# A change to a kernel

A Trainium2 kernel in Tile for eight cores. Each change is traced through the code before it is run; then its result is given, and at the end why.

## The kernel

This version passes the check below.

~~~python
import numpy as np
import ml_dtypes
import concourse.bass as bass
from concourse import mybir
from concourse.libnrt import get_dma_mask_from_physical, logical_to_physical_core_id, PhysicalAddress
BF = mybir.dt.bfloat16
F32 = mybir.dt.float32
ALU = mybir.AluOpType
ACTF = mybir.ActivationFunctionType
AX = mybir.AxisListType
NT = 16
H = 16
CHUNKS = [(0, 512), (512, 768), (768, 1024)]
def input_shard_spec():
    return {"L0_attn_x": (("core_a", "core_b"), None, None)}
def _tables():
    bf = ml_dtypes.bfloat16
    ident = np.eye(128, dtype=np.float32)
    J = np.zeros((128, 128), np.float32)
    for s in range(4):
        for d in range(16):
            for a in range(2):
                J[32 * s + 16 * a + d, 32 * s + d] = 1.0
                J[32 * s + 16 * a + d, 32 * s + 16 + d] = 1.0
    const = np.concatenate([ident, J], axis=1).astype(bf)
    inv = 1.0 / 10000.0 ** (np.arange(0, 16, 2, dtype=np.float32) / 16)
    rope = np.zeros((2, 128, 2048), np.float32)
    mask = np.zeros((2, 128, 64), np.float32)
    for p in range(2):
        pos = np.zeros(2048)
        for j in range(NT):
            i = 64 * j + np.arange(64)
            pos[128 * j:128 * j + 64] = 2 * i + p
            pos[128 * j + 64:128 * j + 128] = 2 * i + 1 - p
        ang = pos[None, :].astype(np.float32) * np.repeat(inv, 2)[:, None]
        for s in range(4):
            rope[p, 32 * s:32 * s + 16] = np.cos(ang)
            rope[p, 32 * s + 16:32 * s + 32] = np.sin(ang)
        c = np.arange(64)[None, :]
        r = np.arange(64)[:, None]
        mask[p, :64] = r <= c
        mask[p, 64:] = (r <= c) if p == 1 else (r < c)
    sel = np.zeros((8, 8, 128), np.float32)
    for e in range(8):
        sel[e, e] = 1.0
    return const, rope.astype(bf), mask.astype(bf), sel.astype(bf)
def kernel(tc, ins, outs):
    nc = tc.nc
    const_np, rope_np, mask_np, sel_np = _tables()
    const_d = nc.inline_tensor(const_np, name="const_tab")
    rope_d = nc.inline_tensor(rope_np, name="rope_tab")
    mask_d = nc.inline_tensor(mask_np, name="mask_tab")
    sel_d = nc.inline_tensor(sel_np.reshape(8, 1024), name="sel_tab")
    x = ins["L0_attn_x"]
    out = outs[0]
    sb = tc.sbuf_pool(name="sb", bufs=1)
    wk_pool = tc.sbuf_pool(name="wk", bufs=2)
    p_pool = tc.sbuf_pool(name="pp", bufs=5)
    ps_s = tc.psum_pool(name="ps_s", bufs=3)
    ps_acc = tc.psum_pool(name="ps_acc", bufs=1)
    ps_m = tc.psum_pool(name="ps_m", bufs=1)
    with sb as sb, wk_pool as wk, p_pool as pp, ps_s as ps_s, ps_acc as ps_acc, ps_m as ps_m:
        _body(tc, nc, ins, out, x, const_d, rope_d, mask_d, sel_d, sb, wk, pp, ps_s, ps_acc, ps_m)
def _body(tc, nc, ins, out, x, const_d, rope_d, mask_d, sel_d, sb, wk, pp, ps_s, ps_acc, ps_m):
    V, A, G, T, S = nc.vector, nc.scalar, nc.gpsimd, nc.tensor, nc.sync
    const = sb.tile([128, 256], BF, name="const")
    ident = const[:, 0:128]
    Jm = const[:, 128:256]
    rope = sb.tile([128, 2048], BF, name="rope")
    mask = sb.tile([128, 64], BF, name="mask")
    sel = sb.tile([8, 1024], BF, name="sel")
    xt = sb.tile([128, NT, 256], BF, name="xt")
    xh = sb.tile([128, NT, 256], BF, name="xh")
    XT = sb.tile([128, 2, 2048], BF, name="XT")
    KT = [sb.tile([128, 2048], BF, name=f"KT{g}") for g in range(4)]
    QT = [sb.tile([128, 1024], BF, name=f"QT{g}") for g in range(4)]
    VP = sb.tile([128, NT, H, 32], BF, name="VP")
    xres = sb.tile([128, 8, 256], BF, name="xres")
    bo_b = sb.tile([128, 256], BF, name="bo_b")
    wq = sb.tile([128, 2, 256], BF, name="wq")
    wkk = sb.tile([128, 2, 256], BF, name="wkk")
    wv = sb.tile([128, 2, 256], BF, name="wv")
    wo = sb.tile([128, 2, 256], BF, name="wo")
    WqT = sb.tile([128, 2, 4, 4, 32], BF, name="WqT")
    WkT = sb.tile([128, 2, 4, 4, 32], BF, name="WkT")
    WvT = sb.tile([128, 2, 256], BF, name="WvT")
    WoT = sb.tile([128, 2, 256], BF, name="WoT")
    w1 = sb.tile([128, 2, 8, 128], BF, name="w1")
    w2 = sb.tile([128, 8, 256], BF, name="w2")
    b1r = sb.tile([8, 128], BF, name="b1r")
    b1 = sb.tile([128, 8], F32, name="b1")
    b2 = sb.tile([8, 256], BF, name="b2")
    rc = sb.tile([8, 2, 256], BF, name="rc")
    WRT = sb.tile([128, 2, 2, 8], BF, name="WRT")
    stat = sb.tile([128, NT, 6], F32, name="stat")
    mv = sb.tile([128, NT, 2], F32, name="mv")
    vp1 = sb.tile([128, NT], F32, name="vp1")
    rstd = sb.tile([128, NT], F32, name="rstd")
    expm = sb.tile([128, 16], F32, name="expm")
    mine = sb.tile([128, 8, 256], BF, name="mine")
    land = sb.tile([128, 8, 8, 256], BF, name="land")
    res1 = sb.tile([128, 8, 256], F32, name="res1")
    gT = sb.tile([8, 1024], BF, name="gT")
    hiT = sb.tile([128, 2, 1024], BF, name="hiT")
    OTS = {q0: [sb.tile([128, q1 - q0], BF, name=f"OT{q0}_{g}") for g in range(4)] for q0, q1 in CHUNKS}
    hs = sb.tile([128, 8, 1024], BF, name="hs")
    p_sp = S.partition_id() % 2
    xv = x[0].rearrange("(j i two) d -> two i j d", two=2, i=64)
    for m in range(4):
        js = slice(4 * m, 4 * m + 4)
        S.dma_start(out=xt[0:64, js, :], in_=xv[bass.ds(p_sp, 1), :, js, :])
        S.dma_start(out=xt[64:128, js, :], in_=xv[bass.ds(1 - p_sp, 1), :, js, :])
        if m == 0:
            S.dma_start(out=rope[:, 0:1024], in_=rope_d[bass.ds(p_sp, 1), :, 0:1024])
        if m == 1:
            S.dma_start(out=mask[:], in_=mask_d[bass.ds(p_sp, 1), :, :])
            S.dma_start(out=rope[:, 1024:2048], in_=rope_d[bass.ds(p_sp, 1), :, 1024:2048])
    xr = x[0].rearrange("(t i two) d -> two i t d", two=2, i=128)
    S.dma_start(out=xres[:], in_=xr[bass.ds(p_sp, 1), :, :, :])
    A.dma_start(out=const[:], in_=const_d[:, :])
    A.dma_start(out=wkk[:], in_=ins["L0_attn_Wk"].rearrange("(h o) i -> o h i", h=2))
    A.dma_start(out=wq[:], in_=ins["L0_attn_Wq"].rearrange("(h o) i -> o h i", h=2))
    A.dma_start(out=wv[:], in_=ins["L0_attn_Wv"].rearrange("(h o) i -> o h i", h=2))
    G.dma_start(out=wo[:], in_=ins["L0_attn_Wo"].rearrange("(h o) i -> o h i", h=2))
    for kf in range(2):
        G.dma_start(out=w1[:, kf], in_=ins["L0_ffn_w1"].rearrange("e (k i) h -> k i e h", k=2)[kf])
    G.dma_start(out=w2[:], in_=ins["L0_ffn_w2"].rearrange("e h d -> h e d"))
    G.dma_start(out=sel[:], in_=sel_d[:, :])
    G.dma_start(out=b1r[:], in_=ins["L0_ffn_b1"][:, :])
    G.dma_start(out=b2[:], in_=ins["L0_ffn_b2"][:, :])
    G.dma_start(out=rc[:, 0, :], in_=ins["L0_ffn_w_route"][:, :])
    G.dma_start(out=rc[:, 1, :], in_=ins["L0_ffn_centroids"][:, :])
    G.dma_start(out=bo_b[:], in_=ins["L0_attn_bo"][None, :].broadcast_to([128, 256]))
    ebase = sb.tile([128, 1], F32, name="ebase")
    G.memset(ebase[:], float(np.e))
    G.memset(expm[:, 0:8], -0.5)
    G.memset(expm[:, 8:16], 0.5)
    G.memset(VP[:, :, :, 16:32], 0.0)
    G.memset(land[:].bitcast(F32), 0.0)
    G.memset(VP[:, :, :, 16:17], 1.0)
    half = [ps_m.tile([128, 2, 256], F32, name="m")]
    turn = [0]
    def mtile(shape, dt=F32):
        ap = half[0][0:shape[0], turn[0], :]
        turn[0] ^= 1
        if dt == BF:
            ap = ap.bitcast(BF)
        n = int(np.prod(shape[1:]))
        ap = ap[:, 0:n]
        if len(shape) == 3:
            return ap.rearrange("p (a b) -> p a b", a=shape[1])
        if len(shape) == 4:
            return ap.rearrange("p (a b c) -> p a b c", a=shape[1], b=shape[2])
        return ap
    def stile(shape, dt=F32):
        return ps_s.tile(shape, dt, name="s", tag="s")
    def prep_qk(w, WT, big):
        pt = big([128, 2, 256], BF)
        for kf in range(2):
            for oh in range(2):
                T.transpose(pt[:, kf, 128 * oh:128 * oh + 128], w[:, oh, 128 * kf:128 * kf + 128], ident)
        src = pt[:].rearrange("p k (h d) -> p (k h) d", d=16)
        dst = WT[:].rearrange("p k g s c -> p (k g s) c")
        A.copy(dst[:, :, 0:16], src)
        A.mul(dst[:, :, 16:32:2], src[:, :, 1:16:2], -1.0)
        A.copy(dst[:, :, 17:32:2], src[:, :, 0:16:2])
    def prep_plain(w, WT, big):
        pt = big([128, 2, 256], BF)
        for kf in range(2):
            for oh in range(2):
                T.transpose(pt[:, kf, 128 * oh:128 * oh + 128], w[:, oh, 128 * kf:128 * kf + 128], ident)
        V.tensor_copy(WT[:], pt[:])
    def ln_stats(m):
        js = slice(4 * m, 4 * m + 4)
        for j in range(4 * m, 4 * m + 4):
            V.bn_stats(stat[:, j, :], xt[:, j, :])
            V.bn_aggr(mv[:, j, :], stat[:, j, :])
        V.tensor_scalar_add(vp1[:, js], mv[:, js, 1], 1e-5)
        G.tensor_tensor(rstd[:, js], vp1[:, js], expm[:, 0:4], ALU.pow)
    def ln_norm(m):
        for j in range(4 * m, 4 * m + 4):
            V.tensor_scalar(xh[:, j, :], xt[:, j, :], mv[:, j, 0:1], rstd[:, j:j + 1], ALU.subtract, ALU.mult)
    def ln_T(m, h, big, eng):
        pt = big([128, 2, 2, 128], BF)
        for jj in range(2):
            for kf in range(2):
                T.transpose(pt[:, kf, jj, :], xh[:, 4 * m + 2 * h + jj, 128 * kf:128 * kf + 128], ident)
        c0 = 512 * m + 256 * h
        evac(eng, XT[:, :, c0:c0 + 256], pt[:].rearrange("p k j t -> p k (j t)"))
    def evac(eng, dst, src):
        if eng == "a":
            A.copy(dst, src)
        else:
            V.tensor_copy(dst, src)
    def k_proj(g, c0, w, big):
        cs = slice(c0, c0 + w)
        ps = big([128, w])
        for kf in range(2):
            T.matmul(ps[:], WkT[:, kf, g].rearrange("p s c -> p (s c)"), XT[:, kf, cs], start=kf == 0, stop=kf == 1)
        V.tensor_tensor(KT[g][:, cs], ps[:], rope[:, cs], ALU.mult)
    def q_proj(g, c0, w, big, eng):
        js = slice(c0 // 64, (c0 + w) // 64)
        ps = big([128, w])
        xo = XT[:].rearrange("p k (j t) -> p k j t", t=128)
        for kf in range(2):
            T.matmul(ps[:], WqT[:, kf, g].rearrange("p s c -> p (s c)"), xo[:, kf, js, 0:64], start=kf == 0, stop=kf == 1)
        km = wk.tile([128, w], BF, name="qm", tag=f"qm{w}")
        ro = rope[:].rearrange("p (j t) -> p j t", t=128)[:, js, 0:64]
        V.tensor_tensor(km[:].rearrange("p (j t) -> p j t", t=64), ps[:].rearrange("p (j t) -> p j t", t=64), ro, ALU.mult)
        yield
        ps2 = big([128, w])
        T.matmul(ps2[:], Jm, km[:], start=True, stop=True)
        evac(eng, QT[g][:, c0:c0 + w], ps2[:])
    def v_proj(j, big):
        ps = big([128, 256])
        for kf in range(2):
            T.matmul(ps[:], XT[:, kf, 128 * j:128 * j + 128], WvT[:, kf, :], start=kf == 0, stop=kf == 1)
        V.tensor_copy(VP[:, j, :, 0:16], ps[:].rearrange("p (h d) -> p h d", d=16))
    def run(gen):
        for _ in gen:
            pass
    def bank_units(q0, q1):
        pieces = []
        for j in range(q1 // 64):
            qs = max(q0, 64 * j)
            pieces.append((j, qs, q1 - qs))
        units, used = [], []
        for pc in pieces:
            for i, u in enumerate(units):
                if used[i] + pc[2] <= 512:
                    u.append((pc, used[i]))
                    used[i] += pc[2]
                    break
            else:
                units.append([(pc, 0)])
                used.append(pc[2])
        return list(zip(units, used))
    acc_cur = {}
    def emit_S(q):
        (q0, q1), g, unit, used = q["chunk"], q["g"], q["unit"], q["used"]
        for j, qs, w in [u[0] for u in unit]:
            ensure(f"K{g}_{j // 4}")
        for m in range(q0 // 256, q1 // 256):
            ensure(f"Q{g}_{m}")
        tiles = [stile([128, 2, 512]) for _ in range(2)]
        for (j, qs, w), off in unit:
            for s in range(4):
                T.matmul(tiles[s // 2][:, s % 2, off:off + w], KT[g][32 * s:32 * s + 32, 128 * j:128 * j + 128],
                         QT[g][32 * s:32 * s + 32, qs:qs + w], start=True, stop=True)
        P = pp.tile([128, 4, 512], BF, name="P")
        q["P"] = P
        for t in range(2):
            A.activation(P[:, 2 * t:2 * t + 2, 0:used], tiles[t][:, :, 0:used], ACTF.Exp, scale=1.0 / 16.0)
        for (j, qs, w), off in unit:
            if 64 * j >= q0:
                G.tensor_tensor(P[:, :, off:off + 64], P[:, :, off:off + 64],
                                mask[:].unsqueeze(1).broadcast_to([128, 4, 64]), ALU.mult)
    def emit_PV(q):
        (q0, q1), g, unit = q["chunk"], q["g"], q["unit"]
        for j, qs, w in [u[0] for u in unit]:
            ensure(f"V{j // 4}")
        if q["first"]:
            acc_cur["t"] = ps_acc.tile([128, 512], F32, name="acc")
        acc = acc_cur["t"]
        n = len(unit)
        for i, ((j, qs, w), off) in enumerate(unit):
            for s in range(4):
                T.matmul(acc[32 * s:32 * s + 32, qs - q0:qs - q0 + w], VP[:, j, 4 * g + s, :],
                         q["P"][:, s, off:off + w], start=q["first"] and i == 0,
                         stop=q["last"] and i == n - 1)
        if q["last"]:
            V.tensor_copy(OTS[q0][g][:, 0:q1 - q0], acc[:, 0:q1 - q0])
            if g == 3:
                done.add(f"O{q0}")
    def tok_tail(t, o, big, OT):
        pt = big([128, 4, 128], BF)
        for g in range(4):
            T.transpose(pt[:, g, :], OT[g][:, o:o + 128], ident)
        pv = pt[:].rearrange("p g (s c) -> p (g s) c", c=32)
        rec = wk.tile([128, 16, 1], F32, name="rec")
        V.reciprocal(rec[:], pv[:, :, 16:17])
        an = wk.tile([128, 16, 16], BF, name="an")
        V.tensor_tensor(an[:], pv[:, :, 0:16], rec[:].broadcast_to([128, 16, 16]), ALU.mult)
        yield
        pt2 = big([128, 2, 128], BF)
        anf = an[:].rearrange("p h d -> p (h d)")
        for kf in range(2):
            T.transpose(pt2[:, kf, :], anf[:, 128 * kf:128 * kf + 128], ident)
        aT = wk.tile([128, 2, 128], BF, name="aT")
        V.tensor_copy(aT[:], pt2[:])
        yield
        po = big([128, 256])
        for kf in range(2):
            T.matmul(po[:], aT[:, kf, :], WoT[:, kf, :], start=kf == 0, stop=kf == 1)
        x1 = res1[:, t, :]
        V.tensor_tensor(x1, po[:], x1, ALU.add)
        st2 = wk.tile([128, 6], F32, name="st2")
        mv2 = wk.tile([128, 2], F32, name="mv2")
        V.bn_stats(st2[:], x1)
        V.bn_aggr(mv2[:], st2[:])
        pin = wk.tile([128, 2], F32, name="pin")
        V.tensor_scalar_add(pin[:, 0:1], mv2[:, 1:2], 1e-5)
        V.tensor_scalar_max(pin[:, 1:2], mv2[:, 1:2], 0.0)
        pw = wk.tile([128, 2], F32, name="pw")
        G.tensor_tensor(pw[:], pin[:], expm[:, 7:9], ALU.pow)
        yield
        xh32 = wk.tile([128, 256], F32, name="xh32")
        V.tensor_scalar(xh32[:], x1, mv2[:, 0:1], pw[:, 0:1], ALU.subtract, ALU.mult)
        hl = wk.tile([128, 2, 256], BF, name="hl")
        G.tensor_copy(hl[:, 0, :], xh32[:])
        G.tensor_tensor(hl[:, 1, :], xh32[:], hl[:, 0, :], ALU.subtract)
        ninv = wk.tile([128, 1], F32, name="ninv")
        V.tensor_scalar(ninv[:], pw[:, 0:1], pw[:, 1:2], 16.0, ALU.mult, ALU.mult)
        V.tensor_scalar_max(ninv[:], ninv[:], 1e-12)
        V.reciprocal(ninv[:], ninv[:])
        yield
        pt3 = big([128, 2, 2, 128], BF)
        for hl_i in range(2):
            for kf in range(2):
                T.transpose(pt3[:, hl_i, kf, :], hl[:, hl_i, 128 * kf:128 * kf + 128], ident)
        loT = wk.tile([128, 2, 128], BF, name="loT")
        V.tensor_copy(hiT[:, :, 128 * t:128 * t + 128], pt3[:, 0])
        V.tensor_copy(loT[:], pt3[:, 1])
        yield
        pr = big([128, 16])
        for i in range(4):
            lt = hiT[:, i % 2, 128 * t:128 * t + 128] if i < 2 else loT[:, i % 2, :]
            T.matmul(pr[:], lt, WRT[:, i % 2].rearrange("p a e -> p (a e)"), start=i == 0, stop=i == 3)
        prs = wk.tile([128, 16], F32, name="prs")
        V.tensor_copy(prs[:], pr[:])
        lg = wk.tile([128, 8], F32, name="lg")
        V.scalar_tensor_tensor(lg[:], prs[:, 8:16], ninv[:], prs[:, 0:8], ALU.mult, ALU.add)
        mx = wk.tile([128, 8], F32, name="mx")
        V.max(mx[:], lg[:])
        dl = wk.tile([128, 1], F32, name="dl")
        V.tensor_tensor(dl[:], mx[:, 1:2], mx[:, 0:1], ALU.subtract)
        ed = wk.tile([128, 1], F32, name="ed")
        G.tensor_tensor(ed[:], ebase[:], dl[:], ALU.pow)
        yield
        ge = wk.tile([128, 2, 8], F32, name="ge")
        om = wk.tile([128, 1], F32, name="om")
        V.tensor_scalar(om[:], ed[:], -1.0, 1.0, ALU.mult, ALU.add)
        V.tensor_scalar(ge[:, 0, :], lg[:], mx[:, 0:1], om[:], ALU.is_ge, ALU.mult)
        V.tensor_scalar(ge[:, 1, :], lg[:], mx[:, 1:2], ed[:], ALU.is_ge, ALU.mult)
        V.tensor_tensor(ge[:, 0, :], ge[:, 0, :], ge[:, 1, :], ALU.add)
        sm = wk.tile([128, 1], F32, name="sm")
        V.tensor_reduce(sm[:], ge[:, 0, :], AX.X, ALU.add)
        V.reciprocal(sm[:], sm[:])
        gb = wk.tile([128, 8], BF, name="gb")
        V.tensor_scalar(gb[:], ge[:, 0, :], sm[:], None, ALU.mult)
        pg = big([8, 128], BF)
        T.transpose(pg[:], gb[:], ident)
        V.tensor_copy(gT[:, 128 * t:128 * t + 128], pg[:])
        yield
    def ffn_up(c0, w, big):
        for e in range(8):
            ph = big([128, 1024])
            for b0 in range(0, w, 512):
                n = min(512, w - b0)
                for kf in range(2):
                    T.matmul(ph[:, b0:b0 + n], w1[:, kf, e, :], hiT[:, kf, c0 + b0:c0 + b0 + n], start=kf == 0, stop=kf == 1)
            A.activation(hs[:, e, c0:c0 + w], ph[:, 0:w], ACTF.Gelu, bias=b1[:, e:e + 1])
    def gate_mul(e, c0, w, big):
        cs = slice(c0, c0 + w)
        pgb = big([128, w])
        T.matmul(pgb[:], sel[:, 128 * e:128 * e + 128], gT[:, cs], start=True, stop=True)
        V.tensor_tensor(hs[:, e, cs], hs[:, e, cs], pgb[:], ALU.mult)
    def ffn_down(t, big):
        ts = slice(128 * t, 128 * t + 128)
        po = big([128, 256])
        for e in range(8):
            T.matmul(po[:], hs[:, e, ts], w2[:, e, :], start=e == 0, stop=False)
        T.matmul(po[:], gT[:, ts], b2[:, :], start=False, stop=True)
        V.tensor_tensor(mine[:, t, :], po[:], res1[:, t, :], ALU.add)
        yield
    done = set()
    tasks = []
    def add(name, gen, deps=()):
        tasks.append((name, gen, deps))
    def step_task(tk):
        try:
            next(tk[1])
        except StopIteration:
            tasks.remove(tk)
            done.add(tk[0])
    def bg_step(n, skip=0):
        ready = [tk for tk in tasks if all(d in done for d in tk[2])]
        for tk in ready[skip:skip + n]:
            step_task(tk)
    def ensure(name):
        while name not in done:
            tk = [t for t in tasks if t[0] == name]
            if not tk:
                raise RuntimeError(name)
            for d in tk[0][2]:
                ensure(d)
            step_task(tk[0])
    def seq(*fns):
        for f in fns:
            r = f()
            if r is not None:
                yield from r
            yield
    def ln_task(m):
        for j in range(4 * m, 4 * m + 4):
            V.bn_stats(stat[:, j, :], xt[:, j, :])
            V.bn_aggr(mv[:, j, :], stat[:, j, :])
            if j % 2:
                yield
        js = slice(4 * m, 4 * m + 4)
        V.tensor_scalar_add(vp1[:, js], mv[:, js, 1], 1e-5)
        G.tensor_tensor(rstd[:, js], vp1[:, js], expm[:, 0:4], ALU.pow)
        yield
        ln_norm(m)
        yield
        ln_T(m, 0, mtile, "v")
        yield
        ln_T(m, 1, mtile, "v")
        yield
    def k_task(g, m):
        for h in range(2):
            k_proj(g, 512 * m + 256 * h, 256, mtile)
            yield
    def q_task(g, m):
        yield from q_proj(g, 256 * m, 256, mtile, "v")
        yield
    def v_task(m):
        for j in range(4 * m, 4 * m + 4):
            v_proj(j, mtile)
            yield
    def prep_task():
        for t in range(0, 8, 2):
            G.tensor_tensor(res1[:, t:t + 2, :], xres[:, t:t + 2, :], bo_b[:].unsqueeze(1).broadcast_to([128, 2, 256]), ALU.add)
        prep_plain(wo, WoT, mtile)
        yield
        pb = mtile([128, 8], BF)
        T.transpose(pb[:], b1r[:], ident[0:8, 0:8])
        V.tensor_copy(b1[:], pb[:])
        yield
        sq = wk.tile([8, 256], F32, name="sq")
        V.tensor_tensor(sq[:], rc[:, 1, :], rc[:, 1, :], ALU.mult)
        ss = wk.tile([8, 1], F32, name="ss")
        V.tensor_reduce(ss[:], sq[:], AX.X, ALU.add)
        G.tensor_tensor(ss[:], ss[:], expm[0:8, 8:9], ALU.pow)
        V.tensor_scalar_max(ss[:], ss[:], 1e-12)
        V.reciprocal(ss[:], ss[:])
        V.tensor_scalar(rc[:, 1, :], rc[:, 1, :], ss[:], None, ALU.mult)
        yield
        pw_ = mtile([128, 2, 2, 8], BF)
        for kf in range(2):
            for a in range(2):
                T.transpose(pw_[:, kf, a, :], rc[:, a, 128 * kf:128 * kf + 128], ident[0:8, 0:8])
        V.tensor_copy(WRT[:], pw_[:])
        yield
    def tail_task(q0, t, big):
        yield from tok_tail(t, 128 * t - q0, big, OTS[q0])
    def gate_task(e, c0, w):
        for b0 in range(c0, c0 + w, 256):
            gate_mul(e, b0, 256, mtile)
            yield
    def down_task(t):
        yield from ffn_down(t, mtile)
        yield
    quads = []
    for ch in CHUNKS:
        us = bank_units(*ch)
        for g in range(4):
            for i, (u, used) in enumerate(us):
                quads.append(dict(chunk=ch, g=g, unit=u, used=used, first=i == 0, last=i == len(us) - 1))
    with tc.manual_schedule():
        for m in range(2):
            ln_stats(m)
        prep_qk(wkk, WkT, stile)
        prep_qk(wq, WqT, stile)
        prep_plain(wv, WvT, stile)
        for m in range(2):
            ln_norm(m)
            for h in range(2):
                ln_T(m, h, stile, "a")
        done.update(["L0", "L1", "K0_0", "K0_1", "Q0_0", "Q0_1"])
        k_proj(0, 0, 512, stile)
        qg = q_proj(0, 0, 512, stile, "a")
        next(qg)
        k_proj(0, 512, 512, stile)
        run(qg)
        add("V0", v_task(0))
        for g in range(1, 4):
            for m in range(2):
                add(f"Q{g}_{m}", q_task(g, m))
                add(f"K{g}_{m}", k_task(g, m))
                if g == 1 and m == 0:
                    add("V1", v_task(1))
        add("L2", ln_task(2))
        add("prep", prep_task())
        for m in (2, 3):
            if m == 3:
                add("L3", ln_task(3), ["L2"])
            add(f"V{m}", v_task(m), [f"L{m}"])
            for g in range(4):
                add(f"K{g}_{m}", k_task(g, m), [f"L{m}"])
                add(f"Q{g}_{m}", q_task(g, m), [f"L{m}"])
        for q0, q1 in CHUNKS[:-1]:
            for t in range(q0 // 128, q1 // 128):
                add(f"T{t}", tail_task(q0, t, mtile), [f"O{q0}", "prep"])
        for e in range(8):
            add(f"G{e}", gate_task(e, 0, 768), ["UP"])
        for t in range(6):
            add(f"D{t}", down_task(t), [f"G{e}" for e in range(8)])
        pend = []
        for q in quads:
            if "UP" not in done and all(f"T{t}" in done for t in range(6)):
                ffn_up(0, 768, stile)
                done.add("UP")
            emit_S(q)
            bg_step(2)
            if len(pend) == 2:
                emit_PV(pend.pop(0))
            bg_step(1)
            pend.append(q)
        for q in pend:
            emit_PV(q)
        for t in (6, 7):
            add(f"T{t}", tail_task(768, t, stile), ["O768", "prep"])
        ensure("T6")
        ensure("T7")
        if "UP" not in done:
            for t in range(6):
                ensure(f"T{t}")
            ffn_up(0, 768, stile)
            done.add("UP")
        ffn_up(768, 256, stile)
        while tasks:
            bg_step(2)
        for e in range(8):
            gate_mul(e, 768, 256, stile)
        for t in (6, 7):
            run(ffn_down(t, stile))
    with tc.collective(replica_groups=[list(range(8))], shared_outs=[land[:]], sems=1) as cc:
        for arm in tc.SwitchCoreId([mybir.EngineType.Pool]):
            r = arm.logical % 8
            base = arm.logical - r
            phys0 = logical_to_physical_core_id(base, arm.node_id_4)
            dst = PhysicalAddress.from_phys(phys0, node_id=arm.node_id_4)
            cc.remote_dma(land[:, r], mine[:], remote_sem=cc.sems[0], pid=dst.pnc, routing_id=dst.rid,
                          dma_engine_mask=get_dma_mask_from_physical(int(arm) % 128, phys0))
            if r == 0:
                n = 0
                for k in range(8):
                    ph = logical_to_physical_core_id(base + k, arm.node_id_4)
                    n += bin(get_dma_mask_from_physical(ph, phys0)).count("1")
                cc.wait_inc(cc.sems[0], n, acquire=[land[:]])
    for r in range(8):
        ov = out[r // 2].rearrange("(t i two) d -> two i t d", i=128, two=2)[r % 2]
        eng = S if r % 2 else A
        eng.dma_start(out=ov, in_=land[:, r])
~~~

## The check

Each version is built for the chip and then run in the instruction-level simulator with its race detector on. The run must end, and the outputs must be finite and agree with the reference within bounds. A version can fail by a data race, a semaphore race, a deadlock, NaN or inf, wrong values, a read of memory that it has not written, or a refusal by the build. The simulator fills memory that was never written with NaN and refuses most reads of bytes that still belong to an earlier tile. Tile gives a tile its slot at its first write; tiles of one tag take their slots in the order in which the code first writes them, while other ready work may be reordered; a deadlock over slots is found when the kernel is built. The race detector takes semaphore waits and drains, with what follows from them, as order. Queue order serves between TensorE's matmuls and transposes, except in the row-tile case below; on another engine it does not order a compute instruction's write after an earlier compute instruction's read, whatever the distance. It also counts as data races, when nothing orders them, two engines on one PSUM bank and 32-partition quadrant, reads included; two matmuls from different row tiles of one tiling mode into one bank and quadrant; and two Pool instructions in which different Q7 cores both read or both write the same 16 partitions, the cores being counted from each operand's start partition. A wait on an engine's compute instruction covers its earlier compute instructions. Most reads of SBUF or PSUM bytes last written under another tensor's name are refused, padding included.

## Change 1, to the kernel above

~~~diff
--- before.py
+++ after.py
@@ -54,7 +54,7 @@
     x = ins["L0_attn_x"]
     out = outs[0]
     sb = tc.sbuf_pool(name="sb", bufs=1)
-    wk_pool = tc.sbuf_pool(name="wk", bufs=2)
+    wk_pool = tc.sbuf_pool(name="wk", bufs=3)
     p_pool = tc.sbuf_pool(name="pp", bufs=5)
     ps_s = tc.psum_pool(name="ps_s", bufs=3)
     ps_acc = tc.psum_pool(name="ps_acc", bufs=1)
@@ -70,7 +70,7 @@
     mask = sb.tile([128, 64], BF, name="mask")
     sel = sb.tile([8, 1024], BF, name="sel")
     xt = sb.tile([128, NT, 256], BF, name="xt")
-    xh = sb.tile([128, NT, 256], BF, name="xh")
+    xh = [sb.tile([128, 4, 256], BF, name=f"xh{i}") for i in range(2)]
     XT = sb.tile([128, 2, 2048], BF, name="XT")
     KT = [sb.tile([128, 2048], BF, name=f"KT{g}") for g in range(4)]
     QT = [sb.tile([128, 1024], BF, name=f"QT{g}") for g in range(4)]
@@ -104,40 +104,42 @@
     hiT = sb.tile([128, 2, 1024], BF, name="hiT")
     OTS = {q0: [sb.tile([128, q1 - q0], BF, name=f"OT{q0}_{g}") for g in range(4)] for q0, q1 in CHUNKS}
     hs = sb.tile([128, 8, 1024], BF, name="hs")
+    A.dma_start(out=const[:], in_=const_d[:, :])
+    A.dma_start(out=wkk[:], in_=ins["L0_attn_Wk"].rearrange("(h o) i -> o h i", h=2))
+    A.dma_start(out=wq[:], in_=ins["L0_attn_Wq"].rearrange("(h o) i -> o h i", h=2))
     p_sp = S.partition_id() % 2
     xv = x[0].rearrange("(j i two) d -> two i j d", two=2, i=64)
-    for m in range(4):
+    xr = x[0].rearrange("(t i two) d -> two i t d", two=2, i=128)
+    def load_x(m):
         js = slice(4 * m, 4 * m + 4)
         S.dma_start(out=xt[0:64, js, :], in_=xv[bass.ds(p_sp, 1), :, js, :])
         S.dma_start(out=xt[64:128, js, :], in_=xv[bass.ds(1 - p_sp, 1), :, js, :])
-        if m == 0:
-            S.dma_start(out=rope[:, 0:1024], in_=rope_d[bass.ds(p_sp, 1), :, 0:1024])
-        if m == 1:
-            S.dma_start(out=mask[:], in_=mask_d[bass.ds(p_sp, 1), :, :])
-            S.dma_start(out=rope[:, 1024:2048], in_=rope_d[bass.ds(p_sp, 1), :, 1024:2048])
-    xr = x[0].rearrange("(t i two) d -> two i t d", two=2, i=128)
+    load_x(0)
+    S.dma_start(out=rope[:, 0:512], in_=rope_d[bass.ds(p_sp, 1), :, 0:512])
+    load_x(1)
+    S.dma_start(out=rope[:, 512:1024], in_=rope_d[bass.ds(p_sp, 1), :, 512:1024])
+    S.dma_start(out=wv[:], in_=ins["L0_attn_Wv"].rearrange("(h o) i -> o h i", h=2))
+    S.dma_start(out=mask[:], in_=mask_d[bass.ds(p_sp, 1), :, :])
+    load_x(2)
+    S.dma_start(out=rope[:, 1024:2048], in_=rope_d[bass.ds(p_sp, 1), :, 1024:2048])
+    load_x(3)
     S.dma_start(out=xres[:], in_=xr[bass.ds(p_sp, 1), :, :, :])
-    A.dma_start(out=const[:], in_=const_d[:, :])
-    A.dma_start(out=wkk[:], in_=ins["L0_attn_Wk"].rearrange("(h o) i -> o h i", h=2))
-    A.dma_start(out=wq[:], in_=ins["L0_attn_Wq"].rearrange("(h o) i -> o h i", h=2))
-    A.dma_start(out=wv[:], in_=ins["L0_attn_Wv"].rearrange("(h o) i -> o h i", h=2))
-    G.dma_start(out=wo[:], in_=ins["L0_attn_Wo"].rearrange("(h o) i -> o h i", h=2))
+    S.dma_start(out=wo[:], in_=ins["L0_attn_Wo"].rearrange("(h o) i -> o h i", h=2))
     for kf in range(2):
-        G.dma_start(out=w1[:, kf], in_=ins["L0_ffn_w1"].rearrange("e (k i) h -> k i e h", k=2)[kf])
-    G.dma_start(out=w2[:], in_=ins["L0_ffn_w2"].rearrange("e h d -> h e d"))
-    G.dma_start(out=sel[:], in_=sel_d[:, :])
-    G.dma_start(out=b1r[:], in_=ins["L0_ffn_b1"][:, :])
-    G.dma_start(out=b2[:], in_=ins["L0_ffn_b2"][:, :])
-    G.dma_start(out=rc[:, 0, :], in_=ins["L0_ffn_w_route"][:, :])
-    G.dma_start(out=rc[:, 1, :], in_=ins["L0_ffn_centroids"][:, :])
-    G.dma_start(out=bo_b[:], in_=ins["L0_attn_bo"][None, :].broadcast_to([128, 256]))
+        S.dma_start(out=w1[:, kf], in_=ins["L0_ffn_w1"].rearrange("e (k i) h -> k i e h", k=2)[kf])
+    S.dma_start(out=w2[:], in_=ins["L0_ffn_w2"].rearrange("e h d -> h e d"))
+    S.dma_start(out=bo_b[:], in_=ins["L0_attn_bo"][None, :].broadcast_to([128, 256]))
+    S.dma_start(out=sel[:], in_=sel_d[:, :])
+    S.dma_start(out=b1r[:], in_=ins["L0_ffn_b1"][:, :])
+    S.dma_start(out=b2[:], in_=ins["L0_ffn_b2"][:, :])
+    S.dma_start(out=rc[:, 0, :], in_=ins["L0_ffn_w_route"][:, :])
+    S.dma_start(out=rc[:, 1, :], in_=ins["L0_ffn_centroids"][:, :])
     ebase = sb.tile([128, 1], F32, name="ebase")
     G.memset(ebase[:], float(np.e))
     G.memset(expm[:, 0:8], -0.5)
     G.memset(expm[:, 8:16], 0.5)
-    G.memset(VP[:, :, :, 16:32], 0.0)
-    G.memset(land[:].bitcast(F32), 0.0)
-    G.memset(VP[:, :, :, 16:17], 1.0)
+    dumi = sb.tile([128, 1], F32, name="dumi")
+    A.activation(dumi[:], expm[:, 0:1], ACTF.Exp)
     half = [ps_m.tile([128, 2, 256], F32, name="m")]
     turn = [0]
     def mtile(shape, dt=F32):
@@ -179,12 +181,12 @@
         G.tensor_tensor(rstd[:, js], vp1[:, js], expm[:, 0:4], ALU.pow)
     def ln_norm(m):
         for j in range(4 * m, 4 * m + 4):
-            V.tensor_scalar(xh[:, j, :], xt[:, j, :], mv[:, j, 0:1], rstd[:, j:j + 1], ALU.subtract, ALU.mult)
+            V.tensor_scalar(xh[m % 2][:, j % 4, :], xt[:, j, :], mv[:, j, 0:1], rstd[:, j:j + 1], ALU.subtract, ALU.mult)
     def ln_T(m, h, big, eng):
         pt = big([128, 2, 2, 128], BF)
         for jj in range(2):
             for kf in range(2):
-                T.transpose(pt[:, kf, jj, :], xh[:, 4 * m + 2 * h + jj, 128 * kf:128 * kf + 128], ident)
+                T.transpose(pt[:, kf, jj, :], xh[m % 2][:, 2 * h + jj, 128 * kf:128 * kf + 128], ident)
         c0 = 512 * m + 256 * h
         evac(eng, XT[:, :, c0:c0 + 256], pt[:].rearrange("p k j t -> p k (j t)"))
     def evac(eng, dst, src):
@@ -204,7 +206,7 @@
         xo = XT[:].rearrange("p k (j t) -> p k j t", t=128)
         for kf in range(2):
             T.matmul(ps[:], WqT[:, kf, g].rearrange("p s c -> p (s c)"), xo[:, kf, js, 0:64], start=kf == 0, stop=kf == 1)
-        km = wk.tile([128, w], BF, name="qm", tag=f"qm{w}")
+        km = wk.tile([128, w], BF, name="qm", tag=f"qm{w}", bufs=3 if w == 256 else 1)
         ro = rope[:].rearrange("p (j t) -> p j t", t=128)[:, js, 0:64]
         V.tensor_tensor(km[:].rearrange("p (j t) -> p j t", t=64), ps[:].rearrange("p (j t) -> p j t", t=64), ro, ALU.mult)
         yield
@@ -251,8 +253,10 @@
         q["P"] = P
         for t in range(2):
             A.activation(P[:, 2 * t:2 * t + 2, 0:used], tiles[t][:, :, 0:used], ACTF.Exp, scale=1.0 / 16.0)
-        for (j, qs, w), off in unit:
-            if 64 * j >= q0:
+    def emit_mask(q):
+        P = q["P"]
+        for (j, qs, w), off in q["unit"]:
+            if 64 * j >= q["chunk"][0]:
                 G.tensor_tensor(P[:, :, off:off + 64], P[:, :, off:off + 64],
                                 mask[:].unsqueeze(1).broadcast_to([128, 4, 64]), ALU.mult)
     def emit_PV(q):
@@ -303,7 +307,7 @@
         V.tensor_scalar_max(pin[:, 1:2], mv2[:, 1:2], 0.0)
         pw = wk.tile([128, 2], F32, name="pw")
         G.tensor_tensor(pw[:], pin[:], expm[:, 7:9], ALU.pow)
-        yield
+        yield 3
         xh32 = wk.tile([128, 256], F32, name="xh32")
         V.tensor_scalar(xh32[:], x1, mv2[:, 0:1], pw[:, 0:1], ALU.subtract, ALU.mult)
         hl = wk.tile([128, 2, 256], BF, name="hl")
@@ -313,7 +317,7 @@
         V.tensor_scalar(ninv[:], pw[:, 0:1], pw[:, 1:2], 16.0, ALU.mult, ALU.mult)
         V.tensor_scalar_max(ninv[:], ninv[:], 1e-12)
         V.reciprocal(ninv[:], ninv[:])
-        yield
+        yield 3
         pt3 = big([128, 2, 2, 128], BF)
         for hl_i in range(2):
             for kf in range(2):
@@ -336,7 +340,7 @@
         V.tensor_tensor(dl[:], mx[:, 1:2], mx[:, 0:1], ALU.subtract)
         ed = wk.tile([128, 1], F32, name="ed")
         G.tensor_tensor(ed[:], ebase[:], dl[:], ALU.pow)
-        yield
+        yield 3
         ge = wk.tile([128, 2, 8], F32, name="ge")
         om = wk.tile([128, 1], F32, name="om")
         V.tensor_scalar(om[:], ed[:], -1.0, 1.0, ALU.mult, ALU.add)
@@ -377,16 +381,19 @@
     tasks = []
     def add(name, gen, deps=()):
         tasks.append((name, gen, deps))
+    clock = [0]
+    hold = {}
     def step_task(tk):
         try:
-            next(tk[1])
+            hold[tk[0]] = clock[0] + (next(tk[1]) or 1)
         except StopIteration:
             tasks.remove(tk)
             done.add(tk[0])
-    def bg_step(n, skip=0):
-        ready = [tk for tk in tasks if all(d in done for d in tk[2])]
-        for tk in ready[skip:skip + n]:
-            step_task(tk)
+    def bg_step(n):
+        for tk in list(tasks):
+            if n and all(d in done for d in tk[2]) and hold.get(tk[0], 0) <= clock[0]:
+                step_task(tk)
+                n -= 1
     def ensure(name):
         while name not in done:
             tk = [t for t in tasks if t[0] == name]
@@ -410,7 +417,7 @@
         js = slice(4 * m, 4 * m + 4)
         V.tensor_scalar_add(vp1[:, js], mv[:, js, 1], 1e-5)
         G.tensor_tensor(rstd[:, js], vp1[:, js], expm[:, 0:4], ALU.pow)
-        yield
+        yield 3
         ln_norm(m)
         yield
         ln_T(m, 0, mtile, "v")
@@ -428,20 +435,30 @@
         for j in range(4 * m, 4 * m + 4):
             v_proj(j, mtile)
             yield
+    def vset_task():
+        for m in range(1, 4):
+            G.memset(VP[:, 4 * m:4 * m + 4, :, 16:32], 0.0)
+            G.memset(VP[:, 4 * m:4 * m + 4, :, 16:17], 1.0)
+            yield
+        for r in range(8):
+            G.memset(land[:, r].bitcast(F32), 0.0)
+            yield 2
     def prep_task():
-        for t in range(0, 8, 2):
-            G.tensor_tensor(res1[:, t:t + 2, :], xres[:, t:t + 2, :], bo_b[:].unsqueeze(1).broadcast_to([128, 2, 256]), ALU.add)
+        for t in range(8):
+            G.tensor_tensor(res1[:, t, :], xres[:, t, :], bo_b[:], ALU.add)
+            yield
         prep_plain(wo, WoT, mtile)
         yield
         pb = mtile([128, 8], BF)
         T.transpose(pb[:], b1r[:], ident[0:8, 0:8])
         V.tensor_copy(b1[:], pb[:])
         yield
-        sq = wk.tile([8, 256], F32, name="sq")
+        sq = wk.tile([8, 256], F32, name="sq", bufs=1)
         V.tensor_tensor(sq[:], rc[:, 1, :], rc[:, 1, :], ALU.mult)
         ss = wk.tile([8, 1], F32, name="ss")
         V.tensor_reduce(ss[:], sq[:], AX.X, ALU.add)
         G.tensor_tensor(ss[:], ss[:], expm[0:8, 8:9], ALU.pow)
+        yield 3
         V.tensor_scalar_max(ss[:], ss[:], 1e-12)
         V.reciprocal(ss[:], ss[:])
         V.tensor_scalar(rc[:, 1, :], rc[:, 1, :], ss[:], None, ALU.mult)
@@ -470,9 +487,10 @@
     with tc.manual_schedule():
         for m in range(2):
             ln_stats(m)
+        G.memset(VP[:, 0:4, :, 16:32], 0.0)
+        G.memset(VP[:, 0:4, :, 16:17], 1.0)
         prep_qk(wkk, WkT, stile)
         prep_qk(wq, WqT, stile)
-        prep_plain(wv, WvT, stile)
         for m in range(2):
             ln_norm(m)
             for h in range(2):
@@ -481,8 +499,10 @@
         k_proj(0, 0, 512, stile)
         qg = q_proj(0, 0, 512, stile, "a")
         next(qg)
+        prep_plain(wv, WvT, stile)
         k_proj(0, 512, 512, stile)
         run(qg)
+        add("VS", vset_task())
         add("V0", v_task(0))
         for g in range(1, 4):
             for m in range(2):
@@ -501,24 +521,28 @@
                 add(f"Q{g}_{m}", q_task(g, m), [f"L{m}"])
         for q0, q1 in CHUNKS[:-1]:
             for t in range(q0 // 128, q1 // 128):
-                add(f"T{t}", tail_task(q0, t, mtile), [f"O{q0}", "prep"])
+                add(f"T{t}", tail_task(q0, t, mtile), [f"O{q0}", "prep"] + ([f"T{t - 2}"] if t >= 2 else []))
         for e in range(8):
             add(f"G{e}", gate_task(e, 0, 768), ["UP"])
         for t in range(6):
             add(f"D{t}", down_task(t), [f"G{e}" for e in range(8)])
-        pend = []
-        for q in quads:
+        n = len(quads)
+        for i, q in enumerate(quads):
+            clock[0] += 1
             if "UP" not in done and all(f"T{t}" in done for t in range(6)):
                 ffn_up(0, 768, stile)
                 done.add("UP")
             emit_S(q)
+            if i >= 2:
+                emit_mask(quads[i - 2])
             bg_step(2)
-            if len(pend) == 2:
-                emit_PV(pend.pop(0))
+            if i >= 3:
+                emit_PV(quads[i - 3])
             bg_step(1)
-            pend.append(q)
-        for q in pend:
-            emit_PV(q)
+        for i in (n - 2, n - 1):
+            emit_mask(quads[i])
+        for i in (n - 3, n - 2, n - 1):
+            emit_PV(quads[i])
         for t in (6, 7):
             add(f"T{t}", tail_task(768, t, stile), ["O768", "prep"])
         ensure("T6")
@@ -530,6 +554,7 @@
             done.add("UP")
         ffn_up(768, 256, stile)
         while tasks:
+            clock[0] += 1
             bg_step(2)
         for e in range(8):
             gate_mul(e, 768, 256, stile)
~~~

### Trace

1. The hunks in order.
 - `wk` goes from 2 to 3 slots per tag.
 - `xh` becomes two tiles of [128, 4, 256].
 - The loads are reordered and leave the GpSimd queue for sync, and `rope` arrives in three pieces.
 - The `VP` and `land` memsets leave the head, and `dumi` is a new activation output.
 - `ln_norm` and `ln_T` index `xh[m % 2]`.
 - `qm512` gets 1 slot and `qm256` gets 3.
 - The mask becomes `emit_mask`.
 - Some yields carry 3, and `hold`/`clock` throttle `bg_step`.
 - `vset_task` is new, `prep_task` is split, and `prep_plain(wv…)` moves.
 - `T{t}` depends on `T{t-2}`, and PV lags three quads instead of two.

2. Space. `xh` falls from 8192 to 4096 bytes.
 - One slot of every tail tag, with `ss`, padded to 32 bytes, is about 4192 bytes, so a third slot adds that. `sq` drops from 2048 to 1024, `qm256` rises from 1024 to 1536, and `qm512` falls from 2048 to 1024.
 - The net change is about −1.4 KB. The total is near 206.4 KB against about 208 KiB, so it fits by more than 5 KiB.
 - PSUM is untouched: 6 + 1 + 1 banks.

3. DMA engines. The Trainium skill's DMA page says a cast during DMA needs GpSimd's queue. Do the moved loads cast?
 - The passing code already loads `xt`, `xres`, `wq`, `wkk` and `wv` into bf16 tiles from sync or scalar, so those inputs are bf16.
 - The dtypes of `Wo`, the FFN tensors and `bo` are not printed. Nothing shown makes them differ, so a small doubt stays.
 - The const tables are bf16 by `astype(bf)`. Every load precedes its readers in code.
 - `q_proj(0, 0, 512)` reads `rope` columns of j = 0..7, that is 0..1023. Both pieces are already issued by then.

4. `xh` reuse. `ln_norm(2)` overwrites `xh[0]`, whose m = 0 transposes stand earlier in code. L3 depends on L2, and `xh[1]` was read by m = 1. Tile tracks these as write-after-read. `4*m + 2*h + jj` modulo 4 is `2*h + jj`, so the index is right.

5. Is `VP[..., 16:32]` set before PV reads it? `ensure(f"V{j // 4}")` does not name VS.
 - VS heads the task list. Trip 0 (clock 1): VS m=1, V0, then Q1_0. Trip 1: VS m=2. Trip 2: VS m=3.
 - The first `emit_PV` is at i = 3, after that trip's `bg_step(2)`. All three memset pairs are issued by then, and j 0..3 are set before the preps. The read order is therefore safe, and Tile adds the waits.

6. `land`. VS clears r = 0 at clock 4, then every second clock, and r = 7 at clock 18. It ends at clock 20, long before the collective, which names `land` in `shared_outs`. Eight slices cover the whole tile.

7. The mask. `emit_mask(quads[i-2])` is at trip i, and PV of that quad is at trip i+1. The end loop masks n−2 and n−1 before the last three PVs, and n−3 was masked at the last trip. At `emit_S(i)`, P tiles i−3..i are live: 4 of 5 slots.

8. `qm256` slots, with 20 + 24 + 32 = 76 quads.
 - Trip 4 starts Q1_1, trip 5's `ensure` completes it, and the same trip starts Q2_0.
 - Trip 6 finishes Q2_0's second part and starts Q2_1. Trip 20's `ensure` runs L2 and Q0_2 to the end with no other Q open. At trip 26 Q1_2 is finished, then Q2_2 starts.
 - At most one or two tiles are open, below 3. `qm512` has one use.

9. The tails, run by hand.
 - `prep` ends at clock 32. T0 and T1 start at 33, wait behind the m = 3 tasks, and end at 53 and 54. T2 and T3 run 53 to 67, and T4 and T5 start at 66 and 67.
 - T4 does step 6 at clock 75 and yields 3, so it is held to 78. T5 does step 6 at 76 and is held to 79.
 - The loop ends at clock 76, so T4 and T5 still owe step 7, with `lg`, `mx` and `ed` live.

10. Then `ensure("T6")` and `ensure("T7")` run before T4's step 7 is written. Does this deadlock on slots?
 - `lg` of T4 and T5 hold two of three slots. T6 takes the third, and all its readers are issued inside `ensure("T6")` before T7 starts.
 - Slots come from a free pool, so T7's `lg` takes the one T6 releases. The same holds for `mx` and `ed`.
 - With two slots T6 would have been stuck, so the third is needed. A strict rotation would instead send T7's `lg` to T4's slot, whose readers come later: a cycle. Allocation at first write from free slots avoids it.
 - `ge`, `om` and `gb` are written in the order T6, T7, T4, T5, each consumed in its own step.

11. After that, `ensure(f"T{t}")` finishes T4 and T5 and the 768-column `ffn_up` runs. `while tasks` advances `clock`, so no hold lasts for ever. G and D have UP done, so the loop ends. `bg_step` iterates over a copy, and each step removes only its own task.

12. Scratch in `half`: each PSUM piece is filled and copied out within one step, so interleaving tasks between yields leaves no live half. `q_proj` takes `ps2` after its yield, with `ps` already read.

13. New operands. `dumi` reads `expm[:, 0:1]` after its memset. `res1[:, t, :]` on Pool takes three SBUF operands starting at partition 0. `prep_plain(wv…)` writes `WvT` before V0's first step. `ss` crosses a yield but has a single user. `rc` is scaled before the `WRT` transposes.

14. Weighing. The riskiest place is T7's `lg` with T4 and T5 unfinished. `wk_pool = tc.sbuf_pool(name="wk", bufs=3)` closes it, given free-pool slots. Less likely is a hidden cast in a moved load. The forecast is a pass, with a slot deadlock as the main alternative.

Verdict before the run: it passes the check (chance of passing: 70 in 100).

### Result

The version passed the check.

## Why change 1 passed

A near version deadlocked:

~~~text
concourse.bass_interp.DeadlockException: Deadlock detected!
Tile mv2_1310 (needed by I-1312, InstBNStatsAggregate from kernel.py::304) is waiting for a slot of tag 'mv2' (without tag= or offset=, a tile's tag is its name) of pool 'wk' (bufs=2); all of that tag's slots are held by mv2_1260, mv2_1272.
If the tiles on a line above must be live at the same time, raise bufs= for their tag or give some of them another tag.
Core 0, ins I-1314, InstTensorScalarPtr from kernel.py::306 deadlocked waiting for instruction I-1312, InstBNStatsAggregate from kernel.py::304 to complete in instruction I-1314
[cut]
~~~

From that version to this one (the hunks that bear on the fault; 4 others are left out):

~~~diff
--- before.py
+++ after.py
@@ -55,5 +55,5 @@
     out = outs[0]
     sb = tc.sbuf_pool(name="sb", bufs=1)
-    wk_pool = tc.sbuf_pool(name="wk", bufs=2)
+    wk_pool = tc.sbuf_pool(name="wk", bufs=3)
     p_pool = tc.sbuf_pool(name="pp", bufs=5)
     ps_s = tc.psum_pool(name="ps_s", bufs=3)
@@ -522,5 +522,5 @@
         for q0, q1 in CHUNKS[:-1]:
             for t in range(q0 // 128, q1 // 128):
-                add(f"T{t}", tail_task(q0, t, mtile), [f"O{q0}", "prep"])
+                add(f"T{t}", tail_task(q0, t, mtile), [f"O{q0}", "prep"] + ([f"T{t - 2}"] if t >= 2 else []))
         for e in range(8):
             add(f"G{e}", gate_task(e, 0, 768), ["UP"])
~~~

The place most likely to break is the tail tasks, which keep `wk` tiles live across yields. `mv2`, for example, is written by `V.bn_aggr(mv2[:], st2[:])` and last read after `yield 3` by `V.tensor_scalar(xh32[:], x1, mv2[:, 0:1], ...)`. A held task lets `bg_step` move on to a later one, so several tails can stand between those two lines.

In the near version all six tails depend only on `O{q0}` and `prep`, and `wk` has 2 slots. The message shows the result: `mv2_1310` waits while `mv2_1260` and `mv2_1272` hold both slots. The last reads that would release them are vector instructions, like the `V.bn_aggr` that is blocked. With a manual schedule they stand behind it in the same queue, so nothing frees a slot.

Here `[f"T{t - 2}"] if t >= 2` keeps at most two background tails open. Only the ensured T6, or T7 after it, can come on top, and `bufs=3` covers that. T6 runs to its end before T7 starts, so three tiles of a tail tag are the most that are live. The rule comes from the message: tiles live at once need as many slots in their tag. The `xh` halves and the smaller `qm512` and `sq` save space for the third slot.

On a chip. No chip run of this version is shown, and a pass in the simulator leaves that open.

The trace in hindsight. The forecast was right. Step 10 decided it, with step 9's count of open tails: two unfinished tails plus one ensured tail need three slots, and the run agrees that a freed slot serves T7. Step 10 does not credit the new dependency, which is what limits the open background tails to two; step 14 names only `bufs=3`.

Step 8's trips hold when run by hand. The first chunk has five units per group, so group 1 starts at quad 5. In trip 4 the last `bg_step(1)` finds VS and K1_0 held and V1 finished by `emit_PV`, so it starts Q1_1, and `emit_S` of quad 5 then completes it.

The pass settles step 3's doubt about moved loads casting. It also bears out step 10's free-slot premise, since a strict rotation would have made T7 wait for T4's slot.

To carry over. When yields with holds let background tasks interleave, count for each pool tag how many tasks can stand between a tile's first write and last read, including tasks forced through by `ensure`, and compare that with `bufs` and the task dependencies.
